# A change to a kernel

A Trainium2 kernel in raw Bass. Each change is traced through the code before it is run; then its result is given, and at the end why.

## The inputs

From the reference program:

~~~python
kernel_name = 'mk_audio_tower_d2_tok_aud1d256_r4_503f62'
~~~

The reference program's inputs, by name, type and shape:

~~~text
x: float32 [64, 8192]
L0_tok_w1: float32 [16, 2, 3]
L0_tok_b1: float32 [16]
L0_tok_g1: float32 [16]
L0_tok_be1: float32 [16]
L0_tok_m1: float32 [16]
L0_tok_v1: float32 [16]
L0_tok_w2: float32 [64, 16, 3]
L0_tok_b2: float32 [64]
L0_tok_g2: float32 [64]
L0_tok_be2: float32 [64]
L0_tok_m2: float32 [64]
L0_tok_v2: float32 [64]
L0_tok_wq: float32 [8, 64]
L0_tok_bq: float32 [8]
L0_tok_wk: float32 [8, 64]
L0_tok_bk: float32 [8]
L0_tok_wv: float32 [64, 64]
L0_tok_bv: float32 [64]
L0_tok_gamma: float32 []
L0_tok_w3: float32 [128, 64, 4]
L0_tok_b3: float32 [128]
L0_tok_g3: float32 [128]
L0_tok_be3: float32 [128]
L0_tok_m3: float32 [128]
L0_tok_v3: float32 [128]
L0_attn_qkv_weight: float32 [192, 64]
L0_attn_qkv_bias: float32 [192]
L0_attn_proj_weight: float32 [64, 64]
L0_attn_proj_bias: float32 [64]
L0_attn_bias_table: float32 [255, 8]
L0_ffn_W_fx: float32 [64, 512]
L0_ffn_b_fx: float32 [512]
L0_ffn_W_x: float32 [64, 512]
L0_ffn_b_x: float32 [512]
L0_ffn_W_slice: float32 [64, 64]
L0_ffn_b_slice: float32 [64]
L0_ffn_W_q: float32 [64, 64]
L0_ffn_W_k: float32 [64, 64]
L0_ffn_W_v: float32 [64, 64]
L0_ffn_W_out: float32 [512, 64]
L0_ffn_b_out: float32 [64]
L0_ffn_temperature: float32 [1, 8, 1, 1]
L1_attn_ln_g: float32 [64]
L1_attn_ln_b: float32 [64]
L1_attn_fwd_w_ih: float32 [192, 64]
L1_attn_fwd_w_hh: float32 [192, 64]
L1_attn_fwd_b_ih: float32 [192]
L1_attn_fwd_b_hh: float32 [192]
L1_attn_rev_w_ih: float32 [192, 64]
L1_attn_rev_w_hh: float32 [192, 64]
L1_attn_rev_b_ih: float32 [192]
L1_attn_rev_b_hh: float32 [192]
L1_attn_gate_w: float32 [64, 128]
L1_attn_gate_b: float32 [64]
L1_attn_out_w: float32 [64, 64]
L1_attn_out_b: float32 [64]
L1_ffn_Wg: float32 [64, 8]
L1_ffn_bg: float32 [8]
L1_ffn_bias: float32 [8]
L1_ffn_W1: float32 [8, 64, 128]
L1_ffn_b1: float32 [8, 128]
L1_ffn_W2: float32 [8, 128, 64]
L1_ffn_b2: float32 [8, 64]
~~~

## The kernel

This version passes the check below. Parts that the changes do not touch are left out, as marked.

~~~python
import numpy as np
import concourse.bass as bass
from concourse import mybir
F32 = mybir.dt.float32
BF16 = mybir.dt.bfloat16
U32 = mybir.dt.uint32
ALU = mybir.AluOpType
ACT = mybir.ActivationFunctionType
X = mybir.AxisListType.X
EPS = 1e-5
B, L, C = 64, 128, 64
NP = B // 2
HEADS, HD = 8, 8
G = 64
E = 8
LEN = 4096
PARTS = [
    ("eye", 128),
# ... lines 19 to 21 left out
    ("a_q", 128), ("a_k", 128), ("a_bq", 1), ("a_bk", 1), ("a_mask", 16), ("a_v", 128), ("a_bv", 128), ("a_p", 128), ("a_bp", 128),
    ("a_bias", HEADS * 128),
# ... lines 24 to 27 left out
    ("m_g", 16), ("m_bg", 64), ("m_bias", 64), ("m_w1", 16 * 128), ("m_b1", 8), ("m_w2", 512 + 32), ("m_b2", 512), ("iota", 8),
]
AT, WIDTH = {}, 0
for _n, _w in PARTS:
    AT[_n] = (WIDTH, _w)
    WIDTH += _w
def build(nc, xp, consts, out):
    def sb(name, shape, dt=F32):
        return nc.alloc_sbuf_tensor(name, shape, dt)
    def sem(name):
        return nc.alloc_semaphore(name)
    cst = sb("cst", [128, WIDTH])
    def c(name, a=0, b=None):
# ... lines 41 to 47 stand in the diff
    big2 = sb("big2", [128, 2 * LEN])
    pt = [nc.alloc_psum_tensor(f"bank{l}", [128, 4 * 512], F32) for l in range(2)]
    def T(l, k, n=1):
        return pt[l][:, 512 * k:512 * (k + n)]
    xin = [big1[0:96, 0:LEN], big1[0:96, LEN:2 * LEN]]
    bn_s = sb("bn_s", [128, 83])
    bn_t = sb("bn_t", [128, 3])
    w1s = sb("w1s", [128, 2 * 128])
    half_neg = sb("half_neg", [128, 1])
    spare = sb("spare", [128, 32])
    one, one_set = sb("one", [128, 1]), sem("one_set")
    h1raw = [big2[:, 512 * k:512 * (k + 1)] for k in range(2)]
    h1 = [big2[:, 1024 + 520 * k:1024 + 520 * k + 514] for k in range(2)]
    h2raw = [big2[:, 2100 + 512 * k:2100 + 512 * (k + 1)] for k in range(2)]
    h2all = xc[:, :, :].rearrange("p (q s) c -> p q (s c)", s=2)
# ... lines 63 to 69 stand in the diff
    b_copy, b_proj, b_q, b_k, b_v = (sem("1b_" + n) for n in ("h2_copied", "projected", "q_ready", "k_ready", "v_ready"))
    b_energy, b_max, b_exp, b_rs, b_norm = (sem("1b_" + n) for n in ("energy", "max", "exp", "rsum", "normed"))
    b_pT, b_pTc, b_att, b_h3, b_c3, b_h = (sem("1b_" + n) for n in ("pT", "pT_copied", "attended", "h3_ready", "conv3", "h_written"))
    gbv_ready = sem("gamma_bv_ready")
    gbv = sb("gbv", [128, 1])
    def buf(name, cols, dt=F32):
        return [sb(f"{name}{l}", [128, cols], dt) for l in range(2)]
    def big2_lane(at, cols):
        return [big2[:, at + cols * l:at + cols * (l + 1)] for l in range(2)]
    h2p = big2_lane(3200, 128)
    bq_s, bk_s = big2_lane(5800, 256), big2_lane(3712, 128)
    bvT = big2_lane(3968, 128)
    bP, bPT = big2_lane(4224, 256), big2_lane(4736, 256)
    bmx, bsum, brs = big2_lane(5248, 2), big2_lane(5252, 2), big2_lane(5256, 2)
    h3g = big2[:, 5260:5260 + 4 * 130].rearrange("p (r n) -> p r n", r=4)
    JA = 8
    def stage1a_pe(pe):
        pe.wait_ge(w_scaled, 1)
        pe.wait_ge(pads_zero, 3)
        with pe.Fori(0, JA // 4) as ii:
            for w, g in ((0, 0), (0, 1), (1, 0), (1, 1)):
# ... lines 91 to 93 left out
                for q in range(4):
                    pe.wait_ge(c1_max, (j * 4) + (q + 1))
# ... lines 96 to 99 left out
                pe.wait_ge(h1_ready, j + 3)
                for p in range(4):
                    pe.wait_ge(c2_max, (j * 4) + (p + 1))
# ... lines 103 to 107 left out
    def stage1a_dve(v):
        with v.Fori(0, JA // 2) as i:
            for g in range(2):
                j = i * 2 + g
                v.wait_ge(h1_ready, j + 1)
                for q in range(4):
                    v.wait_ge(c1_sum, (j * 4) + (q + 1))
                    nc.vector.tensor_reduce(h1raw[g][:, 128 * q:128 * (q + 1)],
                                            T(0, 2 * (q % 2), 2).rearrange("p (n k) -> p n k", k=8), X, ALU.max).then_inc(c1_max, 1)
                v.wait_ge(h2_ready, j + 1)
                for p in range(4):
                    v.wait_ge(c2_sum, (j * 4) + (p + 1))
                    nc.vector.tensor_reduce(h2raw[g][:, 128 * p:128 * (p + 1)],
                                            T(1, p % 2).rearrange("p (n k) -> p n k", k=4), X, ALU.max).then_inc(c2_max, 1)
    def stage1a_act(act):
        act.wait_ge(bn_shift, 2)
        act.wait_ge(pads_zero, 3)
        with act.Fori(0, JA // 2) as i:
            for g in range(2):
                j = i * 2 + g
                act.wait_ge(c1_max, j * 4 + 6)
                nc.scalar.activation(h1[g][:, 1:513], h1raw[g], ACT.Relu, bias=bn_t[:, 0:1]).then_inc(h1_ready, 1)
                act.wait_ge(c2_max, j * 4 + 6)
                nc.scalar.activation(h2all[:, bass.ds(4 * j, 4), :], h2raw[g].rearrange("p (r n) -> p r n", r=4),
                                     ACT.Relu, bias=bn_t[:, 1:2]).then_inc(h2_ready, 1)
    IB = NP // 4
    def stage1b_pe(pe):
        with pe.Fori(0, IB) as i:
            for rr in (0, 2):
                R = [(r, r % 2, i * 4 + (r + 1)) for r in (rr, rr + 1)]
                for r, l, n in R:
                    pe.wait_ge(b_copy, n)
                    if r == 0:
                        pe.wait_ge(b_h, i + 1)
# ... lines 142 to 164 left out
            pe.wait_ge(b_h3, i * 4 + 6)
# ... lines 166 to 169 left out
            m.then_inc(b_c3, 1)
    def stage1b_dve(v):
        v.wait_ge(h2_ready, JA + 2)
        with v.Fori(0, IB) as i:
            for rr in (0, 2):
                R = [(r, r % 2, i * 4 + (r + 1)) for r in (rr, rr + 1)]
                for r, l, n in R:
                    v.wait_ge(b_h3, i * 4 + (r + 1))
                    nc.vector.tensor_copy(h2p[l], h2all[:, i * 4 + r, :]).then_inc(b_copy, 1)
                for r, l, n in R:
                    v.wait_ge(b_proj, n)
                    nc.vector.tensor_scalar(bk_s[l], T(l, 2)[:, 256:384], c("bk"), None, ALU.add).then_inc(b_k, 1)
                for r, l, n in R:
                    v.wait_ge(b_energy, n)
                    nc.vector.tensor_reduce(bmx[l], T(l, 2)[:, 0:256].rearrange("p (s n) -> p s n", s=2), X, ALU.max,
                                            negate=True).then_inc(b_max, 1)
                for r, l, n in R:
                    v.wait_ge(b_exp, n)
                    nc.vector.reciprocal(brs[l], bsum[l]).then_inc(b_rs, 1)
# ... lines 189 to 194 left out
                for r, l, n in R:
                    v.wait_ge(b_att, n)
                    if r == 0:
                        v.wait_ge(b_c3, i + 1)
                    nc.vector.scalar_tensor_tensor(h3g[:, r, 1:129], T(l, 1)[:, 128:256], gbv[:, 0:1], h2p[l],
                                                   ALU.add, ALU.add).then_inc(b_h3, 1)
    def stage1b_act(act):
        with act.Fori(0, IB) as i:
            for rr in (0, 2):
                R = [(r, r % 2, i * 4 + (r + 1)) for r in (rr, rr + 1)]
                for r, l, n in R:
# ... lines 206 to 210 left out
                    nc.scalar.copy(bvT[l], T(l, 1)[:, 0:128]).then_inc(b_v, 1)
                for r, l, n in R:
                    act.wait_ge(b_max, n)
                    nc.scalar.activation(bP[l][:, 0:128], T(l, 2)[:, 0:128], ACT.Exp, bias=bmx[l][:, 0:1], accum_out=bsum[l][:, 0:1])
                    nc.scalar.activation(bP[l][:, 128:256], T(l, 2)[:, 128:256], ACT.Exp, bias=bmx[l][:, 1:2],
                                         accum_out=bsum[l][:, 1:2]).then_inc(b_exp, 1)
                for r, l, n in R:
                    act.wait_ge(b_pT, n)
                    nc.scalar.copy(bPT[l], T(l, 3)[:, 0:256]).then_inc(b_pTc, 1)
            act.wait_ge(b_c3, i + 2)
            nc.scalar.activation(h[:, bass.ds(8 * i, 8), :].rearrange("p (r s) c -> p s r c", s=2),
                                 T(0, 0).rearrange("p (s r c) -> p s r c", s=2, r=4), ACT.Identity,
                                 bias=bn_t[:, 2:3], scale=bn_s[:, 82:83]).then_inc(b_h, 1)
    rowsum, rowsq, rstd = sb("rowsum", [128, B]), sb("rowsq", [128, B]), sb("rstd", [128, B])
    eps_var = sb("eps_var", [128, B])
    squares = [sb(f"squares{k}", [128, 16 * C]) for k in range(2)]
    ln_sum, ln_cent, ln_sq, ln_var, ln_eps, ln_rstd = (sem("ln_" + n) for n in ("sum", "centred", "squared", "var", "eps", "rstd"))
    def blk(t, b):
        return t[:, 16 * b:16 * (b + 1)]
    def norm_dve(v, k, src):
        def variance(b):
            v.wait_ge(ln_sq, 4 * k + b + 1)
            nc.vector.tensor_reduce(blk(rowsq, b), squares[b % 2][:, :].rearrange("p (b c) -> p b c", c=C), X, ALU.add).then_inc(ln_var, 1)
        for b in range(4):
            nc.vector.tensor_reduce(blk(rowsum, b), blk(src, b), X, ALU.add).then_inc(ln_sum, 1)
# ... lines 236 to 238 left out
            nc.vector.scalar_tensor_tensor(blk(xc, b), blk(rowsum, b).unsqueeze(2).to_broadcast([128, 16, C]), -1.0 / C,
                                           blk(src, b), ALU.mult, ALU.add).then_inc(ln_cent, 1)
        variance(3)
    def norm_act(act, k):
        for b in range(4):
# ... lines 244 to 246 left out
            nc.scalar.activation(squares[b % 2][:, :].rearrange("p (b c) -> p b c", c=C), blk(xc, b), ACT.Square).then_inc(ln_sq, 1)
    def norm_pool(pool, k):
        for b in range(4):
            pool.wait_ge(ln_var, 4 * k + b + 1)
            nc.gpsimd.tensor_scalar(blk(eps_var, b), blk(rowsq, b), 1.0 / C, EPS, ALU.mult, ALU.add).then_inc(ln_eps, 1)
            pool.wait_ge(ln_eps, 4 * k + b + 1)
            nc.gpsimd.tensor_tensor(blk(rstd, b), blk(eps_var, b), half_neg[:, 0:1].to_broadcast([128, 16]), ALU.pow).then_inc(ln_rstd, 1)
    def rstd_of(first, n):
        return rstd[:, bass.ds(first, n)].unsqueeze(2).to_broadcast([128, n, C])
    big = [big1, big2]
    def lane(at, cols):
        return [big[l][:, at:at + cols] for l in range(2)]
# ... lines 259 to 388 stand in the diff
    f_uz = lane(3584, 1024)
    f_vw = lane(4608, 768)
    f_le, f_ebd, f_eT = lane(5376, 512), lane(5888, 1024), lane(6912, 1024)
    f_mx, f_rs, f_nr, f_lmx, f_zr = lane(7936, 16), lane(7952, 16), lane(7968, 8), lane(7976, 8), lane(7984, 8)
    f_zz, f_oT = f_le, xT
    fA, fB, fX = sb("fA", [128, 1024]), sb("fB", [128, 1024]), sb("fX", [128, 1024])
    fFT, fXT, fM, fV = big1[0:64, 0:512], big1[0:64, 512:1024], big1[0:64, 1024:1536], big1[0:64, 1536:2048]
    fGT, fsum, fti = big1[0:64, 2048:2112], big1[0:64, 2112:2128], sb("f_tinv", [128, 8])
    f_dve, f_pe = sem("3_setup_vector"), sem("3_setup_products")
    (f_xs_r, f_xs1_r, f_t_r, f_xT_r, f_lg_r, f_mx_r, f_sub_r, f_exp_r, f_sum_r, f_rs_r, f_w_r, f_wt_r, f_s_r, f_wT_r, f_nr_r, f_nr2_r,
     f_tk_r, f_tt_r, f_tT_r, f_u_r, f_vw_r, f_uz0_r, f_uz1_r, f_vwc_r, f_l_r, f_lmx_r, f_ls_r, f_e_r, f_et_r, f_eTa_r, f_eTv_r, f_z_r,
     f_zr_r, f_zz_r, f_o_r, f_oT_r, f_ot_r, f_h_r) = (sem("3_" + n) for n in (
         "rows", "rows_plus_1", "rowsT", "rowsT_copied", "logits", "max", "shifted", "exp", "sum", "rsum", "weights", "weightsT", "slices",
# ... lines 402 to 406 left out
    def setup3_dve(v):
# ... lines 408 to 415 left out
        step(nc.vector.reciprocal(fti[:, :], fti[:, :]))
        for raw, b, to, at in (("f_fxT", "f_bfxT", fFT, 0), ("f_xT", "f_bxT", fXT, 8)):
            part = fsum[:, at:at + 8]
            step(nc.vector.tensor_reduce(part, heads(c(raw)[0:64]), X, ALU.add))
            step(nc.vector.tensor_tensor(part, c(b)[0:64], part, ALU.subtract))
            step(nc.vector.scalar_tensor_tensor(heads(to), part.unsqueeze(2).to_broadcast([64, 8, 64]), 1.0 / C, heads(c(raw)[0:64]),
                                                ALU.mult, ALU.add))
# ... lines 423 to 426 left out
        step(nc.vector.scalar_tensor_tensor(bs, c("f_bslice")[0:64].unsqueeze(1).to_broadcast([64, 8, 64]), 1.0 / C,
                                            heads(T(0, 2)[0:64, :]), ALU.mult, ALU.add))
        step(nc.vector.tensor_tensor(bs, bs, fti[0:64, :].unsqueeze(2).to_broadcast([64, 8, 64]), ALU.mult))
        bs = heads(fX[64:128, 512:1024])
        step(nc.vector.scalar_tensor_tensor(bs, c("f_bslice")[64:128].unsqueeze(1).to_broadcast([64, 8, 64]), 1.0 / C,
                                            heads(T(0, 3)[64:128, :]), ALU.mult, ALU.add))
        step(nc.vector.tensor_tensor(bs, bs, fti[64:128, :].unsqueeze(2).to_broadcast([64, 8, 64]), ALU.mult))
# ... lines 434 to 464 left out
    def stage3_pool(pool):
        with pool.Fori(0, NP // 2) as i:
            LN = [(l, i * 2 + (l + 1)) for l in range(2)]
            for l, n in LN:
                pool.wait_ge(f_h_r, n)
                nc.gpsimd.tensor_tensor(xs[l].rearrange("p (b c) -> p b c", c=C), xc[:, bass.ds(i * 4 + 2 * l, 2), :],
                                        rstd_of(i * 4 + 2 * l, 2), ALU.mult).then_inc(f_xs_r, 1)
                pool.wait_ge(f_xs_r, n)
                nc.gpsimd.tensor_tensor(f_xs1[l].rearrange("p (s c) -> p s c", s=2)[:, :, 0:64], xs[l].rearrange("p (s c) -> p s c", s=2),
                                        one[:, 0:1].unsqueeze(1).to_broadcast([128, 2, 64]), ALU.add).then_inc(f_xs1_r, 1)
            for l, n in LN:
                pool.wait_ge(f_rs_r, n)
                w = f_w[l].rearrange("p (h g) -> p h g", g=64)
                nc.gpsimd.tensor_tensor(w, w, f_rs[l].unsqueeze(2).to_broadcast([128, 16, 64]), ALU.mult).then_inc(f_w_r, 1)
    def regions(l):
        return T(l, 0, 2).rearrange("p (b x) -> p b x", b=2)[:, :, 0:384].rearrange("p b (j y) -> p b j y", y=96)
    def stage3_pe(pe):
        with pe.Fori(0, NP // 2) as i:
            LN = [(l, i * 2 + (l + 1)) for l in range(2)]
            for l, n in LN:
                pe.wait_ge(f_xs_r, n)
                nc.tensor.transpose(T(l, 0)[:, 0:128], xs[l], eye).then_inc(f_t_r, 1)
# ... lines 487 to 550 left out
            for l, n in LN:
                pe.wait_ge(f_oT_r, n)
                nc.tensor.transpose(T(l, 3)[:, 0:128], f_oT[l], eye).then_inc(f_ot_r, 1)
    def stage3_act(act):
        with act.Fori(0, NP // 2) as i:
            LN = [(l, i * 2 + (l + 1)) for l in range(2)]
            for l, n in LN:
                act.wait_ge(f_t_r, n)
                nc.scalar.activation(xT[l], T(l, 0)[:, 0:128], ACT.Identity, bias=one[:, 0:1]).then_inc(f_xT_r, 1)
            for l, n in LN:
                act.wait_ge(f_sub_r, n)
                nc.scalar.activation(f_w[l], f_w[l], ACT.Exp).then_inc(f_exp_r, 1)
            for l, n in LN:
                act.wait_ge(f_wt_r, n)
                nc.scalar.copy(f_wT[l], T(l, 2, 2)).then_inc(f_wT_r, 1)
            for l, n in LN:
                act.wait_ge(f_tt_r, n)
                nc.scalar.copy(f_tT[l], T(l, 2)).then_inc(f_tT_r, 1)
            for l, n in LN:
                act.wait_ge(f_u_r, n)
                nc.scalar.copy(f_uz[l][0:64, 0:512], T(l, 3)[0:64, :]).then_inc(f_uz0_r, 1)
                act.wait_ge(f_vw_r, n)
                nc.scalar.copy(f_vw[l].rearrange("p (k y) -> p k y", y=96)[:, :, 0:64], T(l, 1).rearrange("p (k c) -> p k c", c=64)).then_inc(f_vwc_r, 1)
# ... lines 574 to 579 left out
            for l, n in LN:
                act.wait_ge(f_et_r, n)
                nc.scalar.copy(f_eT[l][:, 0:512], T(l, 2)).then_inc(f_eTa_r, 1)
            for l, n in LN:
                act.wait_ge(f_o_r, n)
                nc.scalar.activation(f_oT[l], T(l, 2)[:, 0:128], ACT.Identity, bias=c("f_bout")).then_inc(f_oT_r, 1)
    def stage3_dve(v):
        with v.Fori(0, NP // 2) as i:
            LN = [(l, i * 2 + (l + 1)) for l in range(2)]
            for l, n in LN:
                v.wait_ge(f_lg_r, n)
                lg = T(l, 0, 2).rearrange("p (h g) -> p h g", g=64)
                nc.vector.tensor_reduce(f_mx[l], lg, X, ALU.max).then_inc(f_mx_r, 1)
                v.wait_ge(f_mx_r, n)
                nc.vector.tensor_tensor(f_w[l].rearrange("p (h g) -> p h g", g=64), lg, f_mx[l].unsqueeze(2).to_broadcast([128, 16, 64]),
                                        ALU.subtract).then_inc(f_sub_r, 1)
            for l, n in LN:
                v.wait_ge(f_exp_r, n)
                nc.vector.tensor_reduce(f_rs[l], f_w[l].rearrange("p (h g) -> p h g", g=64), X, ALU.add).then_inc(f_sum_r, 1)
                v.wait_ge(f_sum_r, n)
                nc.vector.reciprocal(f_rs[l], f_rs[l]).then_inc(f_rs_r, 1)
            for l, n in LN:
                v.wait_ge(f_s_r, n)
                nr = f_nr[l].rearrange("p (s j) -> p s j", s=2)
                nc.vector.tensor_scalar(nr, regions(l)[:, :, :, 64], 1e-5, None, ALU.add).then_inc(f_nr_r, 1)
                v.wait_ge(f_nr_r, n)
                nc.vector.reciprocal(f_nr[l], f_nr[l]).then_inc(f_nr2_r, 1)
# ... lines 607 to 628 left out
            for l, n in LN:
                v.wait_ge(f_ot_r, n)
                hp = h[:, bass.ds(i * 4 + 2 * l, 2), :]
# ... lines 632 to 664 left out
    def stage4_act(act):
        with act.Fori(0, NJ4 // 2) as i:
            for l in range(2):
                act.wait_ge(r_t, i * 2 + (l + 3))
                nc.scalar.activation(xg[0:64, :, bass.ds(i * 8 + 4 * l, 4)].rearrange("p t b -> p b t"),
                                     T(l, 0)[0:64, :].rearrange("p (b t) -> p b t", b=4), ACT.Identity,
                                     bias=c("g_lnb")[0:64], scale=c("g_lng")[0:64]).then_inc(r_xgf, 1)
# ... lines 672 to 729 left out
    def gru_dve(v):
        with v.Fori(0, L // UN) as i:
            for st in range(UN):
# ... lines 733 to 744 left out
                nc.vector.tensor_tensor(g_a[u][:, :], g_omz[u][:, :], g_n[u][:, :], ALU.mult).then_inc(g_ar, 1)
                v.wait_ge(g_ar, n + 1)
                nc.vector.tensor_tensor(g_hs[u][:, :], g_a[u][:, :], g_b[u][:, :], ALU.add).then_inc(g_hr, 1)
    def gru_pool(pool):
        with pool.Fori(0, L // UN) as i:
            for st in range(UN):
# ... lines 751 to 754 left out
                nc.gpsimd.tensor_tensor(big2[64:128, bass.ds((i * (-UN) + (L - 1 - st)) * B, B)], g_a[u][64:128, :], g_b[u][64:128, :],
                                        ALU.add).then_inc(g_yr, 1)
    gg = [big1[0:64, 512 * l:512 * (l + 1)] for l in range(2)]
    cb = [big1[:, 1024 + 512 * l:1024 + 512 * (l + 1)] for l in range(2)]
    o_p, o_g, o_c, o_r, o_o, o_h = (sem("6_" + n) for n in ("products", "gate", "gated", "reverse", "projected", "h_written"))
# ... lines 760 to 774 left out
    def stage6_act(act):
        with act.Fori(0, NJ4 // 2) as i:
            for l in range(2):
                n = i * 2 + (l + 1)
                act.wait_ge(o_p, n)
                nc.scalar.activation(gg[l], T(l, 0)[0:64, :], ACT.Sigmoid, bias=c("g_bgate")[0:64]).then_inc(o_g, 1)
                nc.scalar.activation(cb[l][64:128, :].rearrange("p (b t) -> p b t", b=4),
                                     ys[64:128, :, bass.ds(i * 8 + 4 * l, 4)].rearrange("p t b -> p b t"), ACT.Identity).then_inc(o_r, 1)
    def stage6_dve(v):
        with v.Fori(0, NJ4 // 2) as i:
            LN = [(l, i * 2 + (l + 1)) for l in range(2)]
            for l, n in LN:
                v.wait_ge(o_g, n)
                nc.vector.tensor_tensor(cb[l][0:64, :], T(l, 1)[0:64, :], gg[l], ALU.mult).then_inc(o_c, 1)
            for l, n in LN:
                v.wait_ge(o_o, n)
                hp = h[:, bass.ds(i * 8 + 4 * l, 4), :]
                nc.vector.tensor_tensor(hp, hp, T(l, 2)[:, 0:256].rearrange("p (b c) -> p b c", c=C), ALU.add).then_inc(o_h, 1)
# ... lines 793 to 803 left out
    (m_xs_r, m_t_r, m_xT_r, m_lg_r, m_d_r, m_ex_r, m_comb_r, m_step, m_hp, m_ra, m_rv, m_yp, m_add, m_mul, m_rd, m_h_r) = (
        sem("7_" + n) for n in ("rows", "rowsT", "rowsT_copied", "gate_logits", "top_diff", "top_exp", "combine", "gate_steps", "hidden",
                                "relu_even", "relu_odd", "expert_out", "biased", "weighted", "reduced", "h_written"))
    STEPS7 = 27
    def stage7_pool(pool):
        with pool.Fori(0, NJ7 // 2) as i:
            for l in range(2):
                J = i * 2 + l
                pool.wait_ge(m_t_r, J + 1)
                nc.gpsimd.tensor_tensor(m_xs[l].rearrange("p (b c) -> p b c", c=C), xc[:, bass.ds(i * 16 + 8 * l, 8), :],
                                        rstd_of(i * 16 + 8 * l, 8), ALU.mult).then_inc(m_xs_r, 1)
                pool.wait_ge(m_comb_r, J + 1)
                for s in range(2):
                    for p in range(4):
                        pool.wait_ge(m_add, J * 8 + (4 * s + p + 3))
                        y = m_y[p % 2].rearrange("p (e c) -> p e c", e=8)
                        nc.gpsimd.tensor_tensor(y, y, m_comb[l][:, 8 * (2 * p + s):8 * (2 * p + s) + 8].unsqueeze(2).to_broadcast([128, 8, C]),
                                                ALU.mult).then_inc(m_mul, 1)
# ... lines 822 to 849 left out
    def stage7_act(act):
        with act.Fori(0, NJ7 // 2) as i:
            for l in range(2):
                J = i * 2 + l
                act.wait_ge(m_t_r, J + 3)
                nc.scalar.copy(m_xT[l], T(0, 0)).then_inc(m_xT_r, 1)
                act.wait_ge(m_d_r, J + 1)
                nc.scalar.activation(m_d[l], m_d[l], ACT.Exp).then_inc(m_ex_r, 1)
                for s in range(2):
                    act.wait_ge(m_yp, J * 8 + (4 * s + 4))
                    for e in range(0, 8, 2):
                        act.wait_ge(m_hp, J * 16 + (8 * s + e + 1))
                        nc.scalar.activation(hid[s][:, 512 * e:512 * (e + 1)], T(0, 2), ACT.Relu, bias=c("m_b1", e, e + 1)).then_inc(m_ra, 1)
    def stage7_dve(v):
        def reduce(i, l, s, p):
            v.wait_ge(m_mul, (i * 2 + l) * 8 + (4 * s + p + 1))
            b = 2 * p + s
            nc.vector.tensor_reduce(m_red[l][:, 64 * b:64 * b + 64], m_y[p % 2].rearrange("p (e c) -> p c e", e=8), X, ALU.add).then_inc(m_rd, 1)
        with v.Fori(0, NJ7 // 2) as i:
            for l in range(2):
# ... lines 870 to 886 left out
                nc.vector.tensor_tensor(m_d[l], top[:, :, 1], top[:, :, 0], ALU.subtract).then_inc(m_d_r, 1)
# ... lines 888 to 901 left out
                nc.vector.tensor_tensor(m_comb[l], m_c1[l], m_c2[l], ALU.add).then_inc(m_comb_r, 1)
                assert k[0] == 19 + 8, k[0]
                for s in range(2):
                    v.wait_ge(m_yp, J * 8 + (4 * s + 4))
                    for e in range(1, 8, 2):
                        v.wait_ge(m_hp, J * 16 + (8 * s + e + 1))
                        nc.vector.tensor_scalar(hid[s][:, 512 * e:512 * (e + 1)], T(0, 3), c("m_b1", e, e + 1), 0.0, ALU.add, ALU.max).then_inc(m_rv, 1)
                for s in range(2):
                    for p in range(4):
# ... lines 911 to 913 left out
                        nc.vector.tensor_tensor(m_y[p % 2].rearrange("p (b j c) -> p b j c", b=2, j=4),
                                                y.rearrange("p b (j y) -> p b j y", y=96)[:, :, :, 0:64],
                                                c("m_b2").rearrange("p (b j c) -> p b j c", b=2, j=4), ALU.add).then_inc(m_add, 1)
# ... lines 917 to 920 left out
                hp = h[:, bass.ds(i * 16 + 8 * l, 8), :]
                nc.vector.tensor_tensor(hp, hp, m_red[l].rearrange("p (b c) -> p b c", c=C), ALU.add).then_inc(m_h_r, 1)
    m_bg, m_bg_r = sb("m_bgs", [128, 64]), sem("7_gate_bias")
    with nc.Block() as block:
        @block.sync
        def _(sp):
            sp.dma_start(cst[:, :], consts).then_inc(loaded, 16)
            for i in range(JA // 2):
                if i >= 2:
                    sp.wait_ge(c1_max, 8 * (i - 1) + 2)
                for t in range(3):
                    sp.dma_start(xin[i % 2][32 * t:32 * (t + 1), :], xp[i, :, t:t + LEN]).then_inc(x_loaded[i % 2], 16)
            with sp.Fori(0, NJ7) as j:
                sp.wait_ge(m_h_r, j + 1)
                sp.dma_start(out[bass.ds(j * 8, 8), :, :].rearrange("b l c -> l b c"), h[:, bass.ds(j * 8, 8), :]).then_inc(stored, 16)
            sp.wait_ge(stored, 16 * NJ7)
        @block.gpsimd
        def _(pool):
# ... lines 939 to 941 left out
            nc.gpsimd.tensor_scalar(bn_s[:, :], c("bn_v"), EPS, None, ALU.add).then_inc(bn_var, 1)
            pool.wait_ge(bn_var, 2)
            nc.gpsimd.tensor_tensor(bn_s[:, :], bn_s[:, :], half_neg[:, 0:1].to_broadcast([128, 83]), ALU.pow).then_inc(bn_rs, 1)
# ... lines 945 to 950 left out
            stage3_pool(pool)
            norm_pool(pool, 2)
            norm_pool(pool, 3)
            pool.wait_ge(ln_rstd, 16)
            stage4_pool(pool)
            pool.wait_ge(f_h_r, NP + 2)
            gru_pool(pool)
            norm_pool(pool, 4)
            pool.wait_ge(ln_rstd, 20)
            stage7_pool(pool)
        @block.vector
        def _(v):
# ... lines 963 to 974 stand in the diff
            nc.vector.tensor_tensor(bn_t[:, :], c("bn_b"), c("bn_m"), ALU.subtract).then_inc(bn_scale, 1)
            v.wait_ge(bn_scale, 2)
            nc.vector.tensor_tensor(bn_t[:, :], bn_t[:, :], bn_s[:, 80:83], ALU.mult).then_inc(bn_shift, 1)
            v.wait_ge(bn_shift, 1)
            nc.vector.tensor_tensor(bn_t[:, :], bn_t[:, :], c("bn_be"), ALU.add).then_inc(bn_shift, 1)
            nc.vector.tensor_tensor(w1s[:, :].rearrange("p (a c) -> p a c", c=16), c("w1").rearrange("p (a c) -> p a c", c=16),
# ... lines 981 to 996 stand in the diff
            stage1b_dve(v)
            v.wait_ge(b_h, IB + 1)
# ... lines 999 to 1006 stand in the diff
            for u in range(2):
                nc.vector.memset(g_hs[u][:, :], 0.0).then_inc(g_setup, 1)
            nc.vector.memset(g_a[1][:, :], 0.0).then_inc(g_ar, 1)
            nc.vector.memset(g_b[1][:, :], 0.0).then_inc(g_br, 1)
            nc.vector.tensor_tensor(g_bias[:, :], c("g_bih"), c("g_bhh"), ALU.add).then_inc(g_setup, 1)
            nc.vector.tensor_tensor(m_bg[:, :], c("m_bg"), c("m_bias"), ALU.add).then_inc(m_bg_r, 1)
            v.wait_ge(g_setup, 3)
            nc.vector.tensor_scalar(g_nbz[:, :], g_bias[:, 1:2], -1.0, None, ALU.mult).then_inc(g_hr, 1)
            v.wait_ge(f_h_r, NP + 2)
            norm_dve(v, 2, h)
            stage4_norm_dve(v)
            stage4_dve(v)
            gru_dve(v)
            stage6_dve(v)
            v.wait_ge(o_h, NJ4 + 2)
            norm_dve(v, 4, h)
            v.wait_ge(m_bg_r, 1)
            stage7_dve(v)
        @block.tensor
        def _(pe):
            pe.wait_ge(loaded, 16)
            nc.tensor.matmul(T(1, 3)[:, 0:128], c("a_bv"), c("a_p"), start=True, stop=True).then_inc(a_pb_ps, 1)
# ... lines 1029 to 1035 stand in the diff
            setup3_pe(pe)
            pe.wait_ge(f_dve, SETUP3)
            stage3_pe(pe)
            pe.wait_ge(f_h_r, NP + 2)
            stage4_pe(pe)
            pe.wait_ge(r_xgf, NJ4 + 2)
            pe.wait_ge(r_xgr, NJ4 + 2)
            gru_pe(pe)
            pe.wait_ge(g_yr, L + 2)
            pe.wait_ge(g_hr, L + 1)
            stage6_pe(pe)
            pe.wait_ge(o_h, NJ4 + 2)
            stage7_pe(pe)
        @block.scalar
        def _(act):
            stage1a_act(act)
# ... lines 1052 to 1058 stand in the diff
            act.wait_ge(one_set, 1)
            stage3_act(act)
            norm_act(act, 2)
            norm_act(act, 3)
            act.wait_ge(f_h_r, NP + 2)
            stage4_act(act)
            act.wait_ge(g_setup, 3)
            act.wait_ge(g_hr, 1)
            gru_act(act)
            stage6_act(act)
            norm_act(act, 4)
            stage7_act(act)
def lay_out(w):
    big = np.zeros((128, WIDTH), np.float32)
    def put(name, a):
# ... lines 1074 to 1076 left out
        big[:a.shape[0], o:o + n] = a
    def col(a):
        return np.asarray(a).reshape(-1, 1)
    def rows(a):
        return np.broadcast_to(np.asarray(a).reshape(1, -1), (128, np.asarray(a).size))
# ... lines 1082 to 1086 left out
    put("eye", np.eye(128))
# ... lines 1088 to 1100 left out
    for n, part in (("v", "v"), ("g", "g")):
        a1, a2, a3 = (np.asarray(w[f"L0_tok_{part}{k}"]) for k in (1, 2, 3))
        put("bn_" + n, np.concatenate([rows(a1), rows(a2), col(np.tile(a1, 8)), col(np.tile(a2, 2)), col(a3)], 1))
    for n, part in (("b", "b"), ("m", "m"), ("be", "be")):
        a1, a2, a3 = (np.asarray(w[f"L0_tok_{part}{k}"]) for k in (1, 2, 3))
# ... lines 1106 to 1122 left out
def lay_out_more(w, put, col, rows, diag2):
    qkv = w["L0_attn_qkv_weight"]
# ... lines 1125 to 1127 left out
    put("a_bq", col(np.tile(qkv_b[0:64], 2)))
    put("a_bk", col(np.tile(qkv_b[64:128], 2)))
# ... lines 1130 to 1191 left out
~~~

## The check

Each version is built for the chip and then run in the instruction-level simulator with its race detector on. The run must end, and the outputs must be finite and agree with the reference within bounds. A version can fail by a data race, a semaphore race, a deadlock, NaN or inf, wrong values, a read of memory that it has not written, or a refusal by the build. The simulator fills memory that was never written with NaN and refuses most reads of bytes that still belong to an earlier tile.

## Change 1, to the kernel above

~~~diff
--- before.py
+++ after.py
@@ -41,7 +41,6 @@
         o, w = AT[name]
         return cst[:, o + a:o + (w if b is None else b)]
     eye = c("eye")
-    eye16 = sb("eye16", [128, 128], BF16)
     h = sb("h", [128, B, C])
     xc = sb("xc", [128, B, C])
     big1 = sb("big1", [128, 2 * LEN])
@@ -63,7 +62,7 @@
     loaded = sem("consts_loaded")
     x_loaded = [sem("x_loaded0"), sem("x_loaded1")]
     bn_var, bn_rs, bn_scale, bn_shift = sem("bn_var"), sem("bn_rsqrt"), sem("bn_scale"), sem("bn_shift")
-    w_scaled, pads_zero, eye_cast = sem("conv_weights_scaled"), sem("pads_zero"), sem("eye_cast")
+    w_scaled, pads_zero = sem("conv_weights_scaled"), sem("pads_zero")
     c1_sum, c1_max, h1_ready = sem("conv1_sum"), sem("conv1_max"), sem("h1_ready")
     c2_sum, c2_max, h2_ready = sem("conv2_sum"), sem("conv2_max"), sem("h2_ready")
     stored = sem("out_stored")
@@ -259,130 +258,185 @@
     xs, xT, a_q, a_k = lane(0, 128), lane(128, 128), lane(256, 128), lane(384, 128)
     a_v = lane(512, 2 * 168)
     a_kz = lane(1024, 2048)
-    a_P, a_PT = lane(3072, 1024), lane(4096, 1024)
-    a_mx, a_rs, a_o, a_oT = lane(5120, 8), lane(5128, 8), lane(5136, 128), lane(5264, 128)
-    bias16 = [sb(f"bias16_{k}", [128, HEADS * L], BF16) for k in range(3)]
-    bias_left = big2[:, 6500:7524]
+    a_o, a_oT = lane(5136, 128), lane(5264, 128)
+    def four(at, cols):
+        return [big[k // 2][:, at + cols * (k % 2):at + cols * (k % 2 + 1)] for k in range(4)]
+    a_P, a_PT, a_mx, a_rs = four(3072, 512), four(4096, 512), four(5120, 4), four(5128, 4)
     a_bqs, a_pb = sb("a_bqs", [128, 1]), sb("a_pb", [128, 128])
-    (a_xs_r, a_t_r, a_xT_r, a_qkv_r, a_q_r, a_k_r, a_kz_r, a_sc_r, a_mx_r, a_e_r, a_pt_r, a_pta_r, a_ptv_r, a_av_r, a_rs_r,
+    (a_xs_r, a_t_r, a_xT_r, a_qkv_r, a_q_r, a_v_r, a_k_r, a_kz_r, a_sc_r, a_mx_r, a_e_r, a_pt_r, a_ptc_r, a_av_r, a_rs_r,
      a_o_r, a_ot_r, a_oT_r, a_pr_r, a_h_r) = (sem("2_" + n) for n in (
-         "rows", "rowsT", "rowsT_copied", "qkv", "q_v_ready", "k_ready", "k_spread", "scores", "max", "exp", "pT", "pT_lo", "pT_hi",
+         "rows", "rowsT", "rowsT_copied", "qkv", "q_ready", "v_ready", "k_ready", "k_spread", "scores", "max", "exp", "pT", "pT_copied",
          "attended", "rsum", "heads_out", "outT", "outT_copied", "projected", "h_written"))
-    a_split, a_pb_ps, a_pb_r, a_ones = sem("2_bias_split"), sem("2_pb_product"), sem("2_pb"), sem("2_ones")
+    a_setup, a_pb_ps, a_pb_r, a_ones = sem("2_constants"), sem("2_pb_product"), sem("2_pb"), sem("2_ones")
+    N2 = NP // 2
+    def bank(b):
+        return T(b // 4, b % 4)
+    def back(i, t, d):
+        return (i, t - d) if t >= d else (i - 1, t - d + 8)
+    def exists(i, d, last=N2 - 1):
+        return not isinstance(i, int) or 0 <= i + d <= last
+    def pipelined(engine, slot):
+        for t in range(8):
+            slot(0, t)
+        with engine.Fori(1, N2 - 1) as i:
+            for t in range(8):
+                slot(i, t)
+        for t in range(8):
+            slot(N2 - 1, t)
+        for t in range(5):
+            slot(N2, t)
     def stage2_pool(pool):
-        with pool.Fori(0, NP // 2) as i:
-            for l in range(2):
-                n = i * 2 + (l + 1)
-                pool.wait_ge(a_h_r, n)
-                nc.gpsimd.tensor_tensor(xs[l].rearrange("p (b c) -> p b c", c=C), xc[:, bass.ds(i * 4 + 2 * l, 2), :],
-                                        rstd_of(i * 4 + 2 * l, 2), ALU.mult).then_inc(a_xs_r, 1)
+        def rows(i, l, first=False):
+            n = i * 2 + (l + 1)
+            if not first:
+                pool.wait_ge(a_t_r, n - 2)
+            nc.gpsimd.tensor_tensor(xs[l].rearrange("p (b c) -> p b c", c=C), xc[:, bass.ds(i * 4 + 2 * l, 2), :],
+                                    rstd_of(i * 4 + 2 * l, 2), ALU.mult).then_inc(a_xs_r, 1)
+        def spread(i, l):
+            for u in range(4):
+                pool.wait_ge(a_k_r, i * 2 + (l + 1))
+                nc.gpsimd.tensor_tensor(a_kz[l][:, 512 * u:512 * (u + 1)].rearrange("p (h k) -> p h k", h=4),
+                                        a_k[l].unsqueeze(1).to_broadcast([128, 4, 128]),
+                                        c("a_mask", 4 * u, 4 * u + 4).unsqueeze(2).to_broadcast([128, 4, 128]), ALU.mult).then_inc(a_kz_r, 1)
+        rows(0, 0, True)
+        rows(0, 1, True)
+        spread(0, 0)
+        with pool.Fori(1, N2) as i:
+            rows(i, 0)
+            spread(i - 1, 1)
+            rows(i, 1)
+            spread(i, 0)
+        spread(N2 - 1, 1)
+    def stage2_pe(pe):
+        def rows(i, l):
+            pe.wait_ge(a_xs_r, i * 2 + (l + 1))
+            pe.wait_ge(a_oT_r, i * 2 + (l + 1))
+            nc.tensor.transpose(bank(2)[:, 0:128], xs[l], eye).then_inc(a_t_r, 1)
+        def qkv(i, l):
+            pe.wait_ge(a_xT_r, i * 2 + (l + 1))
+            pe.wait_ge(a_h_r, i * 2 + (l + 1))
+            nc.tensor.matmul(bank(2)[:, 128:256], c("a_q"), xT[l], start=True, stop=True)
+            nc.tensor.matmul(bank(3)[:, 0:128], c("a_k"), xT[l], start=True, stop=True)
+            nc.tensor.matmul(bank(2)[:, 256:384], xT[l], c("a_v"), start=True, stop=True).then_inc(a_qkv_r, 1)
+        def slot(i, t):
+            l, u = t // 4, t % 4
+            if exists(i, 0):
+                if u == 0:
+                    pe.wait_ge(a_q_r, i * 2 + (l + 1))
+                pe.wait_ge(a_kz_r, i * 8 + (t + 1))
+                if t >= 2 or exists(i, -1):
+                    pe.wait_ge(a_mx_r, i * 8 + (t - 1))
+                nc.tensor.matmul(bank(t % 2), a_q[l], a_kz[l][:, 512 * u:512 * (u + 1)], start=True, stop=True).then_inc(a_sc_r, 1)
+            if u == 0 and exists(i, l, N2 - 1):
+                rows(i + l, 1 - l)
+            if u == 1 and exists(i, l, N2 - 1):
+                qkv(i + l, 1 - l)
+            ib, tb = back(i, t, 2)
+            if exists(ib, 0):
+                pe.wait_ge(a_e_r, ib * 8 + (tb + 1))
+                if tb >= 4 or exists(ib, -1):
+                    pe.wait_ge(a_o_r, ib * 8 + (tb - 3))
+                for k in range(4):
+                    m = nc.tensor.transpose(bank(4 + tb % 4)[:, 128 * k:128 * (k + 1)], a_P[tb % 4][:, 128 * k:128 * (k + 1)], eye)
+                m.then_inc(a_pt_r, 1)
+            if u == 3:
+                ij, lj = (i, 0) if l else (i - 1, 1)
+                if exists(ij, 0):
+                    if exists(i, l):
+                        pe.wait_ge(a_v_r, i * 2 + (l + 2))
+                    pe.wait_ge(a_o_r, ij * 8 + (4 * lj + 4))
+                    nc.tensor.transpose(bank(2)[:, 384:512], a_o[lj], eye).then_inc(a_ot_r, 1)
+            if u == 0 and exists(i, -1, N2 - 1):
+                pe.wait_ge(a_oT_r, i * 2 + (l + 2))
+                pe.wait_ge(a_h_r, i * 2 + (l + 1))
+                nc.tensor.matmul(bank(3)[:, 128:256], a_oT[l], c("a_p"), start=True, stop=False)
+                nc.tensor.matmul(bank(3)[:, 128:256], eye, a_pb[:, :], start=False, stop=True).then_inc(a_pr_r, 1)
+            ib, tb = back(i, t, 3)
+            if exists(ib, 0):
+                pe.wait_ge(a_ptc_r, ib * 8 + (tb + 1))
+                if tb % 4 == 0:
+                    pe.wait_ge(a_v_r, ib * 2 + (tb // 4 + 1))
+                at = 168 * (tb % 4 // 2) + 36 * (tb % 2)
+                for k in range(4):
+                    m = nc.tensor.matmul(bank(4 + tb % 4)[:, 96 * k:96 * (k + 1)], a_PT[tb % 4][:, 128 * k:128 * (k + 1)],
+                                         a_v[tb // 4][:, at + 9 * k:at + 9 * k + 96], start=True, stop=True)
+                m.then_inc(a_av_r, 1)
+        rows(0, 0)
+        qkv(0, 0)
+        pipelined(pe, slot)
+    def stage2_act(act):
+        def rows(i, l):
+            act.wait_ge(a_t_r, i * 2 + (l + 1))
+            nc.scalar.copy(xT[l], bank(2)[:, 0:128]).then_inc(a_xT_r, 1)
+        def queries(i, l):
+            act.wait_ge(a_qkv_r, i * 2 + (l + 1))
+            nc.scalar.activation(a_q[l], bank(2)[:, 128:256], ACT.Identity, bias=a_bqs[:, 0:1], scale=-HD ** -0.5).then_inc(a_q_r, 1)
+        def values(i, l):
+            if not isinstance(i, int) or i:
+                act.wait_ge(a_av_r, i * 8 + (4 * l - 4))
             for s in range(2):
-                for l in range(2):
-                    n = i * 2 + (l + 1)
-                    pool.wait_ge(a_k_r, n)
-                    nc.gpsimd.tensor_tensor(a_kz[l][:, 1024 * s:1024 * (s + 1)].rearrange("p (h k) -> p h k", h=8),
-                                            a_k[l].unsqueeze(1).to_broadcast([128, 8, 128]),
-                                            c("a_mask", 8 * s, 8 * s + 8).unsqueeze(2).to_broadcast([128, 8, 128]), ALU.mult).then_inc(a_kz_r, 1)
-    def stage2_pe(pe):
-        with pe.Fori(0, NP // 2) as i:
-            LN = [(l, i * 2 + (l + 1)) for l in range(2)]
-            for l, n in LN:
-                pe.wait_ge(a_xs_r, n)
-                nc.tensor.transpose(T(l, 0)[:, 0:128], xs[l], eye).then_inc(a_t_r, 1)
-            for l, n in LN:
-                pe.wait_ge(a_xT_r, n)
-                nc.tensor.matmul(T(l, 0)[:, 128:256], c("a_q"), xT[l], start=True, stop=True)
-                nc.tensor.matmul(T(l, 0)[:, 256:384], xT[l], c("a_v"), start=True, stop=True)
-                nc.tensor.matmul(T(l, 1)[:, 0:128], c("a_k"), xT[l], start=True, stop=True).then_inc(a_qkv_r, 1)
-            for s in range(2):
-                for l, n in LN:
-                    m = i * 4 + (2 * s + l + 1)
-                    pe.wait_ge(a_q_r, n)
-                    pe.wait_ge(a_kz_r, m)
-                    if s:
-                        pe.wait_ge(a_o_r, m - 2)
-                    for k in range(2):
-                        for part in range(3):
-                            nc.tensor.matmul(T(l, k), eye16[:, :], bias16[part][:, 512 * k:512 * (k + 1)], start=(part == 0), stop=False)
-                        mm = nc.tensor.matmul(T(l, k), a_q[l], a_kz[l][:, 1024 * s + 512 * k:1024 * s + 512 * (k + 1)], start=False, stop=True)
-                    mm.then_inc(a_sc_r, 1)
-                for l, n in LN:
-                    m = i * 4 + (2 * s + l + 1)
-                    pe.wait_ge(a_e_r, m)
-                    for k in range(8):
-                        mm = nc.tensor.transpose(T(l, 2 + k // 4)[:, 128 * (k % 4):128 * (k % 4 + 1)], a_P[l][:, 128 * k:128 * (k + 1)], eye)
-                    mm.then_inc(a_pt_r, 1)
-                for l, n in LN:
-                    m = i * 4 + (2 * s + l + 1)
-                    pe.wait_ge(a_pta_r, m)
-                    pe.wait_ge(a_ptv_r, m)
-                    for k in range(8):
-                        mm = nc.tensor.matmul(T(l, k // 4)[:, 96 * (k % 4):96 * (k % 4 + 1)], a_PT[l][:, 128 * k:128 * (k + 1)],
-                                              a_v[l][:, 168 * s + 9 * k:168 * s + 9 * k + 96], start=True, stop=True)
-                    mm.then_inc(a_av_r, 1)
-            for l, n in LN:
-                pe.wait_ge(a_o_r, i * 4 + (l + 3))
-                nc.tensor.transpose(T(l, 2)[:, 0:128], a_o[l], eye).then_inc(a_ot_r, 1)
-            for l, n in LN:
-                pe.wait_ge(a_oT_r, n)
-                nc.tensor.matmul(T(l, 3)[:, 0:128], a_oT[l], c("a_p"), start=True, stop=False)
-                nc.tensor.matmul(T(l, 3)[:, 0:128], eye, a_pb[:, :], start=False, stop=True).then_inc(a_pr_r, 1)
-    def stage2_act(act):
-        with act.Fori(0, NP // 2) as i:
-            LN = [(l, i * 2 + (l + 1)) for l in range(2)]
-            for l, n in LN:
-                act.wait_ge(a_t_r, n)
-                nc.scalar.copy(xT[l], T(l, 0)[:, 0:128]).then_inc(a_xT_r, 1)
-            for l, n in LN:
-                act.wait_ge(a_qkv_r, n)
-                nc.scalar.activation(a_q[l], T(l, 0)[:, 128:256], ACT.Identity, bias=a_bqs[:, 0:1], scale=HD ** -0.5)
-                for s in range(2):
-                    m = nc.scalar.copy(a_v[l][:, 168 * s:168 * s + 72].rearrange("p (h d) -> p h d", h=8)[:, :, 0:8],
-                                       T(l, 0)[:, 256 + 64 * s:320 + 64 * s].rearrange("p (h d) -> p h d", h=8))
-                m.then_inc(a_q_r, 1)
-            for s in range(2):
-                for l, n in LN:
-                    m = i * 4 + (2 * s + l + 1)
-                    act.wait_ge(a_mx_r, m)
-                    for k in range(8):
-                        mm = nc.scalar.activation(a_P[l][:, 128 * k:128 * (k + 1)], T(l, k // 4)[:, 128 * (k % 4):128 * (k % 4 + 1)],
-                                                  ACT.Exp, bias=a_mx[l][:, k:k + 1])
-                    mm.then_inc(a_e_r, 1)
-                for l, n in LN:
-                    m = i * 4 + (2 * s + l + 1)
-                    act.wait_ge(a_pt_r, m)
-                    nc.scalar.copy(a_PT[l][:, 0:512], T(l, 2)).then_inc(a_pta_r, 1)
-            for l, n in LN:
-                act.wait_ge(a_ot_r, n)
-                nc.scalar.copy(a_oT[l], T(l, 2)[:, 0:128]).then_inc(a_oT_r, 1)
+                m = nc.scalar.copy(a_v[l][:, 168 * s:168 * s + 72].rearrange("p (h d) -> p h d", h=8)[:, :, 0:8],
+                                   bank(2)[:, 256 + 64 * s:320 + 64 * s].rearrange("p (h d) -> p h d", h=8))
+            m.then_inc(a_v_r, 1)
+        def slot(i, t):
+            l, u = t // 4, t % 4
+            if u == 0 and exists(i, l, N2 - 1):
+                rows(i + l, 1 - l)
+            ib, tb = back(i, t, 1)
+            if exists(ib, 0):
+                act.wait_ge(a_mx_r, ib * 8 + (tb + 1))
+                for k in range(4):
+                    P = a_P[tb % 4][:, 128 * k:128 * (k + 1)]
+                    m = nc.scalar.activation(P, P, ACT.Exp, bias=a_mx[tb % 4][:, k:k + 1], scale=-1.0)
+                m.then_inc(a_e_r, 1)
+            if u == 1 and exists(i, l, N2 - 1):
+                queries(i + l, 1 - l)
+            if u == 3 and exists(i, l, N2 - 1):
+                values(i + l, 1 - l)
+            if u == 3:
+                ij, lj = (i, 0) if l else (i - 1, 1)
+                if exists(ij, 0):
+                    act.wait_ge(a_ot_r, ij * 2 + (lj + 1))
+                    nc.scalar.copy(a_oT[lj], bank(2)[:, 384:512]).then_inc(a_oT_r, 1)
+        rows(0, 0)
+        queries(0, 0)
+        values(0, 0)
+        pipelined(act, slot)
     def stage2_dve(v):
-        with v.Fori(0, NP // 2) as i:
-            LN = [(l, i * 2 + (l + 1)) for l in range(2)]
-            for l, n in LN:
-                v.wait_ge(a_qkv_r, n)
-                nc.vector.tensor_scalar(a_k[l], T(l, 1)[:, 0:128], c("a_bk"), None, ALU.add).then_inc(a_k_r, 1)
-            for s in range(2):
-                for l, n in LN:
-                    m = i * 4 + (2 * s + l + 1)
-                    v.wait_ge(a_sc_r, m)
-                    nc.vector.tensor_reduce(a_mx[l], T(l, 0, 2).rearrange("p (h k) -> p h k", h=8), X, ALU.max, negate=True).then_inc(a_mx_r, 1)
-                for l, n in LN:
-                    m = i * 4 + (2 * s + l + 1)
-                    v.wait_ge(a_pt_r, m)
-                    nc.vector.tensor_copy(a_PT[l][:, 512:1024], T(l, 3)).then_inc(a_ptv_r, 1)
-                for l, n in LN:
-                    m = i * 4 + (2 * s + l + 1)
-                    v.wait_ge(a_av_r, m)
-                    res = T(l, 0, 2).rearrange("p (b x) -> p b x", b=2)[:, :, 0:384].rearrange("p b (j y) -> p b j y", y=96)
-                    rs = a_rs[l].rearrange("p (b j) -> p b j", b=2)
-                    nc.vector.reciprocal(rs, res[:, :, :, 8]).then_inc(a_rs_r, 1)
-                    v.wait_ge(a_rs_r, m)
-                    nc.vector.tensor_tensor(a_o[l][:, 64 * s:64 * s + 64].rearrange("p (b j d) -> p b j d", b=2, j=4), res[:, :, :, 0:8],
-                                            rs.unsqueeze(3).to_broadcast([128, 2, 4, 8]), ALU.mult).then_inc(a_o_r, 1)
-            for l, n in LN:
-                v.wait_ge(a_pr_r, n)
-                hp = h[:, bass.ds(i * 4 + 2 * l, 2), :]
-                nc.vector.tensor_tensor(hp, hp, T(l, 3)[:, 0:128].rearrange("p (b c) -> p b c", c=C), ALU.add).then_inc(a_h_r, 1)
+        def keys(i, l):
+            v.wait_ge(a_qkv_r, i * 2 + (l + 1))
+            nc.vector.tensor_scalar(a_k[l], bank(3)[:, 0:128], c("a_bk"), None, ALU.add).then_inc(a_k_r, 1)
+        def slot(i, t):
+            l, u = t // 4, t % 4
+            if exists(i, 0):
+                v.wait_ge(a_sc_r, i * 8 + (t + 1))
+                v.wait_ge(a_setup, 2)
+                for k in range(4):
+                    m = nc.vector.tensor_tensor_reduce(a_P[t % 4][:, 128 * k:128 * (k + 1)], bank(t % 2)[:, 128 * k:128 * (k + 1)],
+                                                       c("a_bias", 512 * (u % 2) + 128 * k, 512 * (u % 2) + 128 * (k + 1)), 1.0, 3e38,
+                                                       ALU.add, ALU.min, a_mx[t % 4][:, k:k + 1])
+                m.then_inc(a_mx_r, 1)
+            if u == 1 and exists(i, l, N2 - 1):
+                keys(i + l, 1 - l)
+            ib, tb = back(i, t, 2)
+            if exists(ib, 0):
+                v.wait_ge(a_pt_r, ib * 8 + (tb + 1))
+                nc.vector.tensor_copy(a_PT[tb % 4], bank(4 + tb % 4)).then_inc(a_ptc_r, 1)
+            if u == 0 and exists(i, -1, N2 - 1):
+                v.wait_ge(a_pr_r, i * 2 + (l - 1))
+                hp = h[:, bass.ds(i * 4 + (2 * l - 4), 2), :]
+                nc.vector.tensor_tensor(hp, hp, bank(3)[:, 128:256].rearrange("p (b c) -> p b c", c=C), ALU.add).then_inc(a_h_r, 1)
+            ib, tb = back(i, t, 3)
+            if exists(ib, 0):
+                v.wait_ge(a_av_r, ib * 8 + (tb + 1))
+                res = bank(4 + tb % 4)[:, 0:384].rearrange("p (j y) -> p j y", y=96)
+                nc.vector.reciprocal(a_rs[tb % 4], res[:, :, 8]).then_inc(a_rs_r, 1)
+                v.wait_ge(a_rs_r, ib * 8 + (tb + 1))
+                at = 32 * (tb % 4)
+                nc.vector.tensor_tensor(a_o[tb // 4][:, at:at + 32].rearrange("p (j d) -> p j d", j=4), res[:, :, 0:8],
+                                        a_rs[tb % 4].unsqueeze(2).to_broadcast([128, 4, 8]), ALU.mult).then_inc(a_o_r, 1)
+        keys(0, 0)
+        pipelined(v, slot)
     f_xs1 = lane(256, 192)
     f_w, f_wT = lane(512, 1024), lane(1536, 1024)
     f_tk, f_tT = lane(2560, 512), lane(3072, 512)
@@ -963,12 +1017,11 @@
             for k in range(2):
                 nc.vector.memset(h1[k], 0.0).then_inc(pads_zero, 1)
             nc.vector.memset(h3g, 0.0).then_inc(pads_zero, 1)
-            for k, (credited, n) in enumerate(((c1_max, 2), (c2_max, 2), (h1_ready, 2), (h2_ready, 2), (b_h3, 2), (b_h, 1), (b_c3, 1), (a_h_r, 2), (f_h_r, 2),
+            for k, (credited, n) in enumerate(((c1_max, 2), (c2_max, 2), (h1_ready, 2), (h2_ready, 2), (b_h3, 2), (b_h, 1), (b_c3, 1), (a_h_r, 3), (a_oT_r, 3), (f_h_r, 2),
                                                (r_t, 2), (r_xgf, 2), (r_xgr, 2), (g_yr, 2), (o_h, 2), (m_t_r, 2), (m_xT_r, 1),
                                                (m_ra, 1), (m_rv, 1), (m_add, 2), (m_yp, 8), (m_rd, 2))):
                 nc.vector.memset(spare[:, k:k + 1], 0.0).then_inc(credited, n)
             v.wait_ge(loaded, 16)
-            nc.vector.tensor_copy(eye16[:, :], eye).then_inc(eye_cast, 1)
             nc.vector.tensor_scalar(gbv[:, :], c("bv"), c("gamma"), None, ALU.mult).then_inc(gbv_ready, 1)
             v.wait_ge(bn_rs, 1)
             nc.vector.tensor_tensor(bn_s[:, :], bn_s[:, :], c("bn_g"), ALU.mult).then_inc(bn_scale, 1)
@@ -981,16 +1034,8 @@
                                     bn_s[:, 0:16].unsqueeze(1).to_broadcast([128, 16, 16]), ALU.mult)
             w2v = c("w2").rearrange("p (a c) -> p a c", c=64)
             nc.vector.tensor_tensor(w2v, w2v, bn_s[:, 16:80].unsqueeze(1).to_broadcast([128, 24, 64]), ALU.mult).then_inc(w_scaled, 1)
-            nc.vector.tensor_copy(bias16[0][:, :], c("a_bias")).then_inc(a_split, 1)
-            v.wait_ge(a_split, 1)
-            nc.vector.tensor_tensor(bias_left, c("a_bias"), bias16[0][:, :], ALU.subtract).then_inc(a_split, 1)
-            v.wait_ge(a_split, 2)
-            nc.vector.tensor_copy(bias16[1][:, :], bias_left).then_inc(a_split, 1)
-            v.wait_ge(a_split, 3)
-            nc.vector.tensor_tensor(bias_left, bias_left, bias16[1][:, :], ALU.subtract).then_inc(a_split, 1)
-            v.wait_ge(a_split, 4)
-            nc.vector.tensor_copy(bias16[2][:, :], bias_left).then_inc(a_split, 1)
-            nc.vector.tensor_scalar(a_bqs[:, :], c("a_bq"), HD ** -0.5, None, ALU.mult).then_inc(a_split, 1)
+            nc.vector.tensor_scalar(c("a_bias"), c("a_bias"), -1.0, None, ALU.mult).then_inc(a_setup, 1)
+            nc.vector.tensor_scalar(a_bqs[:, :], c("a_bq"), -HD ** -0.5, None, ALU.mult).then_inc(a_setup, 1)
             v.wait_ge(a_pb_ps, 1)
             nc.vector.tensor_tensor(a_pb[:, :], T(1, 3)[:, 0:128], c("a_bp"), ALU.add).then_inc(a_pb_r, 1)
             stage1a_dve(v)
@@ -999,8 +1044,9 @@
             for l in range(2):
                 nc.vector.memset(a_v[l], 1.0).then_inc(a_ones, 1)
             norm_dve(v, 0, h)
+            v.wait_ge(a_setup, 2)
             stage2_dve(v)
-            v.wait_ge(a_h_r, NP + 2)
+            v.wait_ge(a_h_r, NP + 3)
             norm_dve(v, 1, h)
             setup3_dve(v)
             stage3_dve(v)
@@ -1029,7 +1075,6 @@
             stage1a_pe(pe)
             pe.wait_ge(h2_ready, JA + 2)
             stage1b_pe(pe)
-            pe.wait_ge(a_split, 6)
             pe.wait_ge(a_pb_r, 1)
             pe.wait_ge(b_h, IB + 1)
             stage2_pe(pe)
@@ -1052,7 +1097,7 @@
             stage1b_act(act)
             norm_act(act, 0)
             act.wait_ge(a_ones, 2)
-            act.wait_ge(a_split, 6)
+            act.wait_ge(a_setup, 2)
             stage2_act(act)
             norm_act(act, 1)
             act.wait_ge(f_dve, SETUP3)
~~~

### Trace

1. The hunks, in order.
- `eye16` and semaphore `eye_cast` go.
- Stage 2 layout: `a_P`, `a_PT`, `a_mx`, `a_rs` become four buffers each, and `bias16` and `bias_left` go. New semaphores are `a_v_r`, `a_ptc_r` and `a_setup`. `bank(b)` names the eight PSUM banks.
- Stage 2 becomes a pipeline over units of four heads. Banks 0 and 1 hold scores; bank 2 holds rowsT, q, v and outT; bank 3 holds k and the projection; banks 4 to 7 hold pT and attended.
- Credits: `a_h_r` 3, `a_oT_r` 3.
- Setup: the bias split is replaced by negating `c("a_bias")` and a negated `a_bqs`.
- Waits: `a_h_r, NP + 3`, and `a_setup` on two engines; the `a_split` waits go.

2. Notation: half g = 2i+l, slot s = 8i+t, so unit s is t of half s//4. In half g the PE prepares pair g+1 (`rows(i + l, 1 - l)`), transposes the output of pair g-1, and projects pair g-2.

3. Arithmetic. `a_q` holds minus the scaled query, and `a_bias` is negated, so `tensor_tensor_reduce` with add then min leaves -(score+bias) in `a_P` and minus the maximum in `a_mx`. `ACT.Exp, bias=a_mx..., scale=-1.0` then gives exp(score - max). The bias slice `512 * (u % 2)` stays within 1024 columns, and the mask slice 4u..4u+4 within 16. The greatest `a_v` column is 168+36+27+96 = 327, inside 336. One reduction input is in PSUM and one in SBUF, which the Trainium skill's PSUM page allows for VectorE. The values agree.

4. Layout: `four(3072, 512)` covers 3072..4096 of each big buffer, `a_PT` ends at 5120, `a_mx` at 5128, `a_rs` at 5136, where `a_o` starts. There is no overlap.

5. Does DVE overwrite `a_P` while unit s-4 is still in use? At slot s-2 it waited `a_pt_r` for unit s-4, and that transpose came after `a_e_r`. Closed for `a_P` and `a_mx`. `a_PT` for unit n is written at DVE slot n+2; slot n-1 waited `a_av_r` for unit n-4. `a_o` of pair g is written from slot 4g+3; slot 4g waited `a_pr_r` for pair g-2, which follows its outT transpose. `a_v` is guarded by `a_av_r, i * 8 + (4 * l - 4)`: pair 2 waits 4 and pair 3 waits 8, the units that used each lane.

6. Do Pool's writes wait? `rows` for pair g waits `a_t_r` ≥ g-1, covering pair g-2 on that lane. `spread` waits `a_k_r` ≥ g+1. That follows qkv(g), issued after all scores of pair g-2; matmuls complete in program order by the tensor page. Closed.

7. Ends of the loops. Slot (0,0): `back(0,0,2)` is (-1,6), which does not exist. At i=1, tb is 5, 6 or 7 of iteration 0. At i=N2, t runs 0..4: outT of the last pair at t=3, its projection at t=4. `a_h_r` ends at NP+3. The last `a_oT_r` target is 2·N2+3 = NP+3. Counts agree.

8. Could it deadlock? At u=3, PE waits `a_v_r` for the next pair; ACT issues `values` there before its `a_ot_r` wait. Its own `a_av_r` target for pair g is 4g-4, reached at PE slot 4g-2, before ACT's slot 4g-1. PE's u=0 projection needs the outT copy from ACT's preceding slot, and DVE's add waits that projection. No cycle appears.

9. Bank 3: PE writes, DVE reads. The projection at u=0 comes after a score that waited `a_kz_r`, hence after `keys` read the bank. qkv(g) waits `a_h_r` ≥ g+1, real count g-2, so the add for pair g-3 is done, the projection just issued. Closed. Banks 4 to 7 alternate PE and DVE through `a_pt_r`, `a_ptc_r`, `a_av_r` and `a_o_r`. Banks 0 and 1 use `a_mx_r` two units back.

10. Bank 2: PE writes, ACT reads. In the steady state, qkv(g) is followed by outT, which waits `pe.wait_ge(a_v_r, i * 2 + (l + 2))`, so `values(g)` has read. The next `rows` waits `a_oT_r`, so the outT copy has read. Does this hold while there is no output to transpose yet?

11. Slot (0,3): u=3, l=0, so (ij, lj) = (-1, 1), and `exists(ij, 0)` is false. The `a_v_r` wait sits inside that branch and is skipped. The first trip therefore runs:
- PE before the pipeline: `rows(0,0)`, `qkv(0,0)`. ACT: `rows`, `queries(0,0)`, `values(0,0)`.
- PE slot (0,0): waits `a_q_r` ≥ 1, `a_kz_r` ≥ 1, then score, then `rows(0,1)` with `a_xs_r` ≥ 2 and `a_oT_r` ≥ 2. The last is met by the three credits.
`a_q_r` is raised by `queries`, before `values`. So the transpose into `bank(2)[:, 0:128]` and ACT's copies from `bank(2)[:, 256...]` have no order between them. In time, Pool's spread probably delays the transpose past the copies, but nothing enforces that.

12. The second occurrence: slot (0,4), `rows(1,0)`, against `values(0,1)`, which ACT issues in slot (0,3) after exp of unit 2. PE's preceding waits are `a_q_r` ≥ 2 (from slot (0,1)), `a_kz_r` ≥ 5, `a_mx_r` ≥ 3, `a_xs_r` ≥ 3, `a_oT_r` ≥ 3 (credits). Slot (0,3) adds `a_e_r` ≥ 2, `a_ptc_r` ≥ 1 and `a_v_r` ≥ 1, the latter only for pair 0. None follows `values(0,1)`. After `a_e_r` = 2, ACT runs four exps and then the copies, while PE runs a few transposes and matmuls before `rows(1,0)`, so the two can come close together in time.

13. Do the bytes overlap? No: columns 0:128 against 256:384. qkv, which would rewrite the v columns, waits `a_xT_r`, raised by an ACT copy queued after `values`, so the data itself is ordered. But the Trainium skill's PSUM page says a TensorE write and a ScalarE read collide on one bank and quadrant even at disjoint columns, and asks for semaphores by bank. All 128 partitions are used on both sides. From slot (0,7) on, `exists(0, 0)` is true and `a_v_r` ≥ 3 is waited, so the gap is confined to the first two halves.

14. Hand-over from stage 1b: PE waits `b_h, IB + 1` before bank 2 is first written, DVE waits the same before stage 2, and `a_ones` precedes ACT's `a_v` writes. Pool's own entry waits are in omitted lines.

15. Weighing: arithmetic, buffers, counts and progress close. The open fault is bank 2 in the prologue, where PE's `rows` is unordered with ACT's `values`, twice. If the detector judges by order, it is met at slot (0,0); if by overlap in time, slot (0,4) is the likelier and the kernel may escape. The forecast is a PSUM bank conflict reported as a data race.

Verdict before the run: it fails with a data race (chance of passing: 37 in 100).

### Result

The version failed with a data race.

~~~text
PsumBankConflict: PSUM bank conflict (core 0): PE WRITE(bank0) and the earlier Activation READ(bank0) both use PSUM bank 2, partitions 0-31, and nothing orders them: the earlier instruction is Activation instruction #224 and engine PE is only synchronized with Activation instructions through #222.
Prior Instruction I-4441 : ACT TensorCopy out=[dt.float32@big1_set+680:[[8192, 128], [9, 8], [1, 8]]] in=[dt.float32@bank0_set+1344:[[2048, 128], [1, 64]]]  update:S[2_v_ready]++1
Current Instruction I-2674 :  PE Matmult wait:S[2_outT_copied]>=2 out=[dt.float32@bank0_set+1024:[[2048, 128], [1, 128]]] in=[dt.float32@cst_set:[[11816, 128], [1, 128]], dt.float32@big2_set:[[8192, 128], [1, 128]]] start_tensor_calc=True stop_tensor_calc=True is_transpose=True tile_size=(128, 128) tile_position=(0, 0)  update:S[2_rowsT]++1
~~~

## Trying a fix

Step 11: PE's `rows(0,1)`, waiting `2_outT_copied` >= 2, transposes from `big2` into bank 2 while Activation #224, the second copy of `values(0,0)`, may still read it; PE is synchronized only through #222, `queries(0,0)`. `rows` must wait `a_v_r` for the previous pair, also at step 12's place.

~~~diff
--- before.py
+++ after.py
@@ -312,4 +312,6 @@
             pe.wait_ge(a_xs_r, i * 2 + (l + 1))
             pe.wait_ge(a_oT_r, i * 2 + (l + 1))
+            if not isinstance(i, int) or i * 2 + l:
+                pe.wait_ge(a_v_r, i * 2 + l)
             nc.tensor.transpose(bank(2)[:, 0:128], xs[l], eye).then_inc(a_t_r, 1)
         def qkv(i, l):
~~~

`values` of pair p-1 raises `a_v_r` to p, so `rows` for pair p now follows every read of the earlier q and v columns. ACT reaches `values(0,0)` before the pipeline and `values(0,1)` after the exp of unit 2, whose score PE has already issued, so no cycle arises. Later halves already had this order through the outT wait. The remaining risk is a hidden fault at the hand-over to lines left out, or in the values. Chance of passing: 85 in 100.

The patched version passed the check.

The run confirms that `pe.wait_ge(a_v_r, i * 2 + l)` in `rows` cures the fault, with values and counts intact; the patched version was not run on a chip. It gives up only PE's freedom to transpose pairs 1 and 2 before the previous `values` copies; from pair 3 on the outT wait already gave that order. Raising `a_q_r` after `values`, as before the change, would also serve the first `rows(0,1)`; that variant was not run.

## Why change 1 failed

By the Trainium skill's PSUM page a TensorE write and a ScalarE read must be ordered per bank and quadrant, disjoint columns included. Before the change `a_q_r` was raised by the last v copy, and each lane had its own bank for q and v. A chip is harmed if the two accesses overlap in time; in the failing version nothing forbids it.

The trace in hindsight. The forecast before the change was right, and step 11 decided it. Step 15's doubt, that overlap in time might let the kernel escape, is settled: this check judges by order. Step 12's second pair, `rows(1,0)` against `values(0,1)`, was not reported, as the run ended at the first; the patched version waits `a_v_r` >= 2 there. Step 14 left Pool's entry waits open because their lines are left out. Step 11's remark that Pool's spread "probably delays the transpose" is a guess and was not tested.

To carry over. When a pipeline's guard on a shared PSUM bank sits inside a branch for an older unit, run the prologue slots where that branch is false, and check that another wait orders the two engines on that bank and quadrant, disjoint columns included.
